# DLRM tower: six 1000-row embedding lookups moved to one-hot matmuls on the tensor engine, with the last tile's final two features split off as a late part

A Trainium2 kernel in raw Bass, reviewed for correctness before it was run.

## The reference

~~~python
import numpy as np
import jax
import jax.numpy as jnp
def _softmax(x, axis=-1):
    return jax.nn.softmax(x, axis=axis)
def _gelu(x):
    return jax.nn.gelu(x, approximate=True)
def _silu(x):
    return jax.nn.silu(x)
def _sigmoid(x):
    return jax.nn.sigmoid(x)
def _layernorm(x, axis=-1, eps=1e-05):
    m = jnp.mean(x, axis=axis, keepdims=True)
    v = jnp.var(x, axis=axis, keepdims=True)
    return (x - m) / jnp.sqrt(v + eps)
def _scatter_add(tgt, idx, src, axis=0):
    return tgt.at[idx].add(src)
def _segment_sum(src, seg, n):
    return jax.ops.segment_sum(src, seg, n)
kernel_name = 'mk_dlrm_tower_d1_rec_r8_167dae'
def setup_inputs(seed: int=0):
    np.random.seed(seed)
    _w = jnp.asarray
    def _rec_inputs():
        import jax
        import jax.numpy as jnp
        _tk = jax.random.key(seed)
        ids = jnp.stack([jax.random.randint(jax.random.fold_in(_tk, 200 + f), (512,), 0, v, jnp.int32) for f, v in enumerate([1000, 1000, 125000, 1000, 12500, 12500, 1000, 1250, 1000, 12500, 12500, 1000, 1000, 1250, 1000, 1000, 1000, 12500, 1000, 12500, 1000, 1250, 1250, 1250, 12500, 1250])], axis=1)
        tbl_0 = 0.05 * jax.random.normal(jax.random.fold_in(_tk, 500 + 0), (1000, 128), jnp.float32)
        tbl_1 = 0.05 * jax.random.normal(jax.random.fold_in(_tk, 500 + 1), (1000, 128), jnp.float32)
        tbl_2 = 0.05 * jax.random.normal(jax.random.fold_in(_tk, 500 + 2), (125000, 128), jnp.float32)
        tbl_3 = 0.05 * jax.random.normal(jax.random.fold_in(_tk, 500 + 3), (1000, 128), jnp.float32)
        tbl_4 = 0.05 * jax.random.normal(jax.random.fold_in(_tk, 500 + 4), (12500, 128), jnp.float32)
        tbl_5 = 0.05 * jax.random.normal(jax.random.fold_in(_tk, 500 + 5), (12500, 128), jnp.float32)
        tbl_6 = 0.05 * jax.random.normal(jax.random.fold_in(_tk, 500 + 6), (1000, 128), jnp.float32)
        tbl_7 = 0.05 * jax.random.normal(jax.random.fold_in(_tk, 500 + 7), (1250, 128), jnp.float32)
        tbl_8 = 0.05 * jax.random.normal(jax.random.fold_in(_tk, 500 + 8), (1000, 128), jnp.float32)
        tbl_9 = 0.05 * jax.random.normal(jax.random.fold_in(_tk, 500 + 9), (12500, 128), jnp.float32)
        tbl_10 = 0.05 * jax.random.normal(jax.random.fold_in(_tk, 500 + 10), (12500, 128), jnp.float32)
        tbl_11 = 0.05 * jax.random.normal(jax.random.fold_in(_tk, 500 + 11), (1000, 128), jnp.float32)
        tbl_12 = 0.05 * jax.random.normal(jax.random.fold_in(_tk, 500 + 12), (1000, 128), jnp.float32)
        tbl_13 = 0.05 * jax.random.normal(jax.random.fold_in(_tk, 500 + 13), (1250, 128), jnp.float32)
        tbl_14 = 0.05 * jax.random.normal(jax.random.fold_in(_tk, 500 + 14), (1000, 128), jnp.float32)
        tbl_15 = 0.05 * jax.random.normal(jax.random.fold_in(_tk, 500 + 15), (1000, 128), jnp.float32)
        tbl_16 = 0.05 * jax.random.normal(jax.random.fold_in(_tk, 500 + 16), (1000, 128), jnp.float32)
        tbl_17 = 0.05 * jax.random.normal(jax.random.fold_in(_tk, 500 + 17), (12500, 128), jnp.float32)
        tbl_18 = 0.05 * jax.random.normal(jax.random.fold_in(_tk, 500 + 18), (1000, 128), jnp.float32)
        tbl_19 = 0.05 * jax.random.normal(jax.random.fold_in(_tk, 500 + 19), (12500, 128), jnp.float32)
        tbl_20 = 0.05 * jax.random.normal(jax.random.fold_in(_tk, 500 + 20), (1000, 128), jnp.float32)
        tbl_21 = 0.05 * jax.random.normal(jax.random.fold_in(_tk, 500 + 21), (1250, 128), jnp.float32)
        tbl_22 = 0.05 * jax.random.normal(jax.random.fold_in(_tk, 500 + 22), (1250, 128), jnp.float32)
        tbl_23 = 0.05 * jax.random.normal(jax.random.fold_in(_tk, 500 + 23), (1250, 128), jnp.float32)
        tbl_24 = 0.05 * jax.random.normal(jax.random.fold_in(_tk, 500 + 24), (12500, 128), jnp.float32)
        tbl_25 = 0.05 * jax.random.normal(jax.random.fold_in(_tk, 500 + 25), (1250, 128), jnp.float32)
        _rk = jax.random.fold_in(_tk, 7)
        r_dense_features = -0.000520686 + 1.00062 * jax.random.normal(jax.random.fold_in(_rk, 101), (512, 128), jnp.float32)
        W_top1 = 0.0405887 * jax.random.normal(jax.random.fold_in(_tk, 801), (607, 512), jnp.float32)
        W_top2 = 0.0441942 * jax.random.normal(jax.random.fold_in(_tk, 802), (512, 256), jnp.float32)
        W_top3 = 0.0625 * jax.random.normal(jax.random.fold_in(_tk, 803), (256, 1), jnp.float32)
        b_top1 = jnp.zeros((512,), jnp.float32)
        b_top2 = jnp.zeros((256,), jnp.float32)
        return (r_dense_features, ids, tbl_0, tbl_1, tbl_2, tbl_3, tbl_4, tbl_5, tbl_6, tbl_7, tbl_8, tbl_9, tbl_10, tbl_11, tbl_12, tbl_13, tbl_14, tbl_15, tbl_16, tbl_17, tbl_18, tbl_19, tbl_20, tbl_21, tbl_22, tbl_23, tbl_24, tbl_25, W_top1, b_top1, W_top2, b_top2, W_top3)
    r_dense_features, ids, tbl_0, tbl_1, tbl_2, tbl_3, tbl_4, tbl_5, tbl_6, tbl_7, tbl_8, tbl_9, tbl_10, tbl_11, tbl_12, tbl_13, tbl_14, tbl_15, tbl_16, tbl_17, tbl_18, tbl_19, tbl_20, tbl_21, tbl_22, tbl_23, tbl_24, tbl_25, W_top1, b_top1, W_top2, b_top2, W_top3 = _rec_inputs()
    def _L0_rec_setup():
        import jax, jax.numpy as jnp
        import numpy as np
        NUM_SPARSE = 26
        EMBED_DIM = 128
        BATCH = 2048
        key = jax.random.key(seed)
        k1, k2 = jax.random.split(key)
        dense_features = jax.random.normal(k1, (BATCH, EMBED_DIM), dtype=jnp.float32)
        sparse_features = jax.random.normal(k2, (BATCH, NUM_SPARSE, EMBED_DIM), dtype=jnp.float32)
        return {'dense_features': dense_features, 'sparse_features': sparse_features}
    _L0_rec_all = _L0_rec_setup()
    _L0_rec_in = {k: v for k, v in _L0_rec_all.items() if k in ()}
    del _L0_rec_all
    return {'r_dense_features': r_dense_features, 'ids': ids, 'tbl_0': tbl_0, 'tbl_1': tbl_1, 'tbl_2': tbl_2, 'tbl_3': tbl_3, 'tbl_4': tbl_4, 'tbl_5': tbl_5, 'tbl_6': tbl_6, 'tbl_7': tbl_7, 'tbl_8': tbl_8, 'tbl_9': tbl_9, 'tbl_10': tbl_10, 'tbl_11': tbl_11, 'tbl_12': tbl_12, 'tbl_13': tbl_13, 'tbl_14': tbl_14, 'tbl_15': tbl_15, 'tbl_16': tbl_16, 'tbl_17': tbl_17, 'tbl_18': tbl_18, 'tbl_19': tbl_19, 'tbl_20': tbl_20, 'tbl_21': tbl_21, 'tbl_22': tbl_22, 'tbl_23': tbl_23, 'tbl_24': tbl_24, 'tbl_25': tbl_25, 'W_top1': W_top1, 'b_top1': b_top1, 'W_top2': W_top2, 'b_top2': b_top2, 'W_top3': W_top3}
def reference(r_dense_features, ids, tbl_0, tbl_1, tbl_2, tbl_3, tbl_4, tbl_5, tbl_6, tbl_7, tbl_8, tbl_9, tbl_10, tbl_11, tbl_12, tbl_13, tbl_14, tbl_15, tbl_16, tbl_17, tbl_18, tbl_19, tbl_20, tbl_21, tbl_22, tbl_23, tbl_24, tbl_25, W_top1, b_top1, W_top2, b_top2, W_top3):
    import jax
    import jax.numpy as jnp
    def _L0_rec_ref(dense_features, sparse_features):
        import jax, jax.numpy as jnp
        import numpy as np
        NUM_SPARSE = 26
        EMBED_DIM = 128
        BATCH = 2048
        F = NUM_SPARSE + 1
        combined = jnp.concatenate([dense_features[:, None, :], sparse_features], axis=1)
        interactions = jnp.einsum('bfd,bgd->bfg', combined, combined)
        iu, ju = jnp.triu_indices(F, k=1)
        interactions_flat = interactions[:, iu, ju]
        return jnp.concatenate([dense_features, interactions_flat], axis=1)
    e = jnp.stack([tbl_0[ids[:, 0]], tbl_1[ids[:, 1]], tbl_2[ids[:, 2]], tbl_3[ids[:, 3]], tbl_4[ids[:, 4]], tbl_5[ids[:, 5]], tbl_6[ids[:, 6]], tbl_7[ids[:, 7]], tbl_8[ids[:, 8]], tbl_9[ids[:, 9]], tbl_10[ids[:, 10]], tbl_11[ids[:, 11]], tbl_12[ids[:, 12]], tbl_13[ids[:, 13]], tbl_14[ids[:, 14]], tbl_15[ids[:, 15]], tbl_16[ids[:, 16]], tbl_17[ids[:, 17]], tbl_18[ids[:, 18]], tbl_19[ids[:, 19]], tbl_20[ids[:, 20]], tbl_21[ids[:, 21]], tbl_22[ids[:, 22]], tbl_23[ids[:, 23]], tbl_24[ids[:, 24]], tbl_25[ids[:, 25]]], axis=1)
    z = _L0_rec_ref(r_dense_features, e)
    z = z.reshape(z.shape[0], -1)
    h = jnp.concatenate([z, r_dense_features], axis=1)
    h = jnp.maximum(h @ W_top1 + b_top1, 0.0)
    h = jnp.maximum(h @ W_top2 + b_top2, 0.0)
    y = h @ W_top3
    return y
_drawn_inputs = setup_inputs
def setup_inputs(seed=0):
    import zlib
    import numpy as np
    out = dict(_drawn_inputs(seed))
    spreads = {'b_top1': (0.0, 0.1), 'b_top2': (0.0, 0.1)}
    factors = {}
    for name, (base, spread) in spreads.items():
        noise = np.random.default_rng([zlib.crc32(name.encode()), seed]).standard_normal(out[name].shape)
        drawn = base * np.exp(spread * noise) if base else spread * noise
        out[name] = jnp.asarray(drawn.astype(out[name].dtype))
    for name, factor in factors.items():
        out[name] = (out[name] * factor).astype(out[name].dtype)
    return out
~~~

## The kernel before

This version passed the check below.

~~~python
from contextlib import ExitStack
import numpy as np
import concourse.bass as bass
from concourse import mybir
P = 128
QUAD = 32
BATCH, DIM, SPARSE = 512, 128, 26
FEATS = SPARSE + 1
TILES = BATCH // P
SLOTS = P // 4
HID1, HID2 = 512, 256
N1, N2 = HID1 // P, HID2 // P
COLS = FEATS - 1
CHUNKS = -(-COLS // 4)
BANK = 512
SLOTS_PER_BANK = 16
GROUP = 4
FIELD_AT = list(range(FEATS))
GATHERED = list(range(1, FEATS))
GROUPS = [GATHERED[i:i + GROUP] for i in range(0, len(GATHERED), GROUP)]
def chunk_rows(c):
    return QUAD * (min(4, COLS - 4 * c) - 1) + FEATS
def tower(nc, dense, ids, tables, w_inter, w_dense, b1, w2, b2, w3, out):
    fp32, i32 = mybir.dt.float32, mybir.dt.int32
    ALU, ACT = mybir.AluOpType, mybir.ActivationFunctionType
    with ExitStack() as ctx:
        def sb(name, shape, dt=fp32):
            return ctx.enter_context(nc.sbuf_tensor(name, shape, dt))
        def pb(name, cols):
            return ctx.enter_context(nc.psum_tensor(name, [P, cols], fp32))
        def sem(name):
            return ctx.enter_context(nc.semaphore(name))
        ids_sb = sb("ids_sb", [P, TILES * SPARSE], i32)
        dense_sb = sb("dense_sb", [P, TILES, DIM])
        gathered = sb("gathered", [P, TILES, len(GATHERED), DIM])
        featT = sb("featT", [P, BATCH, FEATS])
        denseT = sb("denseT", [P, BATCH])
        zT = sb("zT", [P, CHUNKS, BATCH])
        w_inter_sb = sb("w_inter_sb", [P, CHUNKS, HID1])
        w_dense_sb = sb("w_dense_sb", [P, 2, HID1])
        w_dsum = sb("w_dsum", [P, HID1])
        w2_sb = sb("w2_sb", [P, N1, HID2])
        w3_sb = sb("w3_sb", [P, N2])
        b1_sb = sb("b1_sb", [P, N1])
        b2_sb = sb("b2_sb", [P, N2])
        h1 = sb("h1", [P, N1, P])
        h2 = sb("h2", [P, N2, P])
        y_sb = sb("y_sb", [1, BATCH])
        ident = sb("ident", [P, P])
        fill_ps = [pb(f"fill_ps{i}", BANK) for i in range(2)]
        gram_ps = [pb(f"gram_ps{i}", 2 * BANK) for i in range(2)]
        h1_ps = pb("h1_ps", BANK)
        h2_ps = pb("h2_ps", BANK)
        ids_in = sem("ids_in")
        dense_in = sem("dense_in")
        w_inter_in = sem("w_inter_in")
        w_dense_in = sem("w_dense_in")
        w2_in = sem("w2_in")
        small_in = sem("small_in")
        rows_in = [[sem(f"rows_in{t}_{g}") for g in range(len(GROUPS))] for t in range(TILES)]
        ident_zero = sem("ident_zero")
        ident_ready = sem("ident_ready")
        zT_zeroed = sem("zT_zeroed")
        dsum_ready = sem("dsum_ready")
        filled = [sem(f"filled{i}") for i in range(2)]
        fill_read = [sem(f"fill_read{i}") for i in range(2)]
        gram_ready = sem("gram_ready")
        z_dve = sem("z_dve")
        z_act = sem("z_act")
        h1_psum = sem("h1_psum")
        h1_ready = sem("h1_ready")
        h2_psum = sem("h2_psum")
        h2_ready = sem("h2_ready")
        y_psum = sem("y_psum")
        y_ready = sem("y_ready")
        out_done = sem("out_done")
        block = ctx.enter_context(nc.Block())
        def fill_no(t, g):
            return 1 + t * len(GROUPS) + g
        def fills_of_bank(bank, upto):
            return (upto - bank + 1) // 2
        def group_source(bank, g):
            n = len(GROUPS[g])
            return fill_ps[bank][:, 0:n * P].rearrange("d (f b) -> d b f", f=n)
        def group_target(t, g):
            first = GROUPS[g][0]
            return featT[:, t * P:(t + 1) * P, first:first + len(GROUPS[g])]
        def z_source(t, j, q):
            view = gram_ps[t % 2][QUAD * j:QUAD * j + FEATS, :].rearrange("i (k w) -> i k w", k=2)
            view = view[:, :, 0:SLOTS_PER_BANK * COLS].rearrange("i k (s g) -> i k s g", g=COLS)
            return view[:, :, :, q:COLS:4].rearrange("i k s c -> i c k s")
        def z_target(t, j, q):
            n = len(range(q, COLS, 4))
            b0 = t * P + j * SLOTS
            return zT[QUAD * q:QUAD * q + FEATS, 0:n, b0:b0 + SLOTS].rearrange("i c (k s) -> i c k s", k=2)
        @block.sync
        def _(sp):
            sp.dma_start(ids_sb[:, :], ids).then_inc(ids_in, 16)
            sp.dma_start(dense_sb[:, :, :], dense.rearrange("(t p) d -> p t d", p=P)).then_inc(dense_in, 16)
            sp.dma_start(w_inter_sb[:, :, :], w_inter).then_inc(w_inter_in, 16)
            sp.wait_ge(y_ready, TILES)
            sp.dma_start(out.rearrange("b a -> a b"), y_sb[:, :]).then_inc(out_done, 16)
            sp.wait_ge(out_done, 16)
        @block.gpsimd
        def _(pool):
            pool.memset(ident[:, :], 0.0).then_inc(ident_zero, 1)
            pool.wait_ge(ident_zero, 1)
            pool.affine_select(out=ident[:, :], in_=ident[:, :], compare_op=ALU.not_equal, fill=1.0,
                               base=0, pattern=[[-1, P]], channel_multiplier=1).then_inc(ident_ready, 1)
            pool.wait_ge(ids_in, 16)
            for t in range(TILES):
                for g, group in enumerate(GROUPS):
                    for pos in group:
                        table = FIELD_AT[pos] - 1
                        col = t * SPARSE + table
                        pool.indirect_dma_start(
                            out=gathered[:, t, pos - 1, :], out_offset=None, in_=tables[table],
                            in_offset=bass.IndirectOffsetOnAxis(ap=ids_sb[:, col:col + 1], axis=0),
                        ).then_inc(rows_in[t][g], 16)
        @block.scalar
        def _(act):
            act.dma_start(w_dense_sb[:, :, :], w_dense).then_inc(w_dense_in, 16)
            act.dma_start(w2_sb[:, :, :], w2.rearrange("(k p) n -> p k n", p=P)).then_inc(w2_in, 16)
            act.dma_start(w3_sb[:, :], w3).then_inc(small_in, 16)
            act.dma_start(b1_sb[:, :], b1).then_inc(small_in, 16)
            act.dma_start(b2_sb[:, :], b2).then_inc(small_in, 16)
            def fill_to_featT(t, g):
                n = fill_no(t, g)
                if n % 2 == 1:
                    act.wait_ge(filled[1], n // 2 + 1)
                    nc.scalar.activation(group_target(t, g), group_source(1, g), ACT.Copy) \
                        .then_inc(fill_read[1], 1)
            def hidden2(t):
                act.wait_ge(h2_psum, t + 1)
                for n in range(N2):
                    nc.scalar.activation(h2[:, n, :], h2_ps[:, n * P:(n + 1) * P], ACT.Relu,
                                         bias=b2_sb[:, n:n + 1]).then_inc(h2_ready, 1)
            for t in range(TILES):
                for g in range(len(GROUPS)):
                    fill_to_featT(t, g)
                    if t == 1 and g == 1:
                        act.wait_ge(small_in, 48)
                    if t > 0 and g == 2:
                        hidden2(t - 1)
                act.wait_ge(gram_ready, t + 1)
                if t == 0:
                    act.wait_ge(zT_zeroed, 1)
                for j in (2, 3):
                    for q in range(4):
                        nc.scalar.activation(z_target(t, j, q), z_source(t, j, q), ACT.Copy) \
                            .then_inc(z_act, 1)
            hidden2(TILES - 1)
        @block.vector
        def _(dve):
            nc.vector.memset(zT[:, :, :], 0.0).then_inc(zT_zeroed, 1)
            dve.wait_ge(filled[0], 1)
            nc.vector.tensor_copy(denseT[:, :], fill_ps[0][:, :])
            nc.vector.tensor_copy(featT[:, :, 0], fill_ps[0][:, :]).then_inc(fill_read[0], 1)
            dve.wait_ge(w_dense_in, 16)
            nc.vector.tensor_tensor(w_dsum[:, :], w_dense_sb[:, 0, :], w_dense_sb[:, 1, :], ALU.add) \
                .then_inc(dsum_ready, 1)
            def fill_to_featT(t, g):
                n = fill_no(t, g)
                if n % 2 == 0:
                    dve.wait_ge(filled[0], n // 2 + 1)
                    nc.vector.tensor_copy(group_target(t, g), group_source(0, g)).then_inc(fill_read[0], 1)
            def hidden1(t):
                dve.wait_ge(h1_psum, t + 1)
                for n in range(N1):
                    nc.vector.tensor_scalar(h1[:, n, :], h1_ps[:, n * P:(n + 1) * P], b1_sb[:, n:n + 1], 0.0,
                                            ALU.add, ALU.max).then_inc(h1_ready, 1)
            def scores(t):
                dve.wait_ge(y_psum, t + 1)
                nc.vector.tensor_copy(y_sb[0:1, t * P:(t + 1) * P], h2_ps[0:1, N2 * P:(N2 + 1) * P]) \
                    .then_inc(y_ready, 1)
            for t in range(TILES):
                for g in range(len(GROUPS)):
                    fill_to_featT(t, g)
                    if t == 1 and g == 1:
                        dve.wait_ge(small_in, 48)
                    if t > 0 and g == 1:
                        hidden1(t - 1)
                    if t > 0 and g == 3:
                        scores(t - 1)
                dve.wait_ge(gram_ready, t + 1)
                if t == 0:
                    dve.wait_ge(zT_zeroed, 1)
                for j in (0, 1):
                    for q in range(4):
                        nc.vector.tensor_copy(z_target(t, j, q), z_source(t, j, q)).then_inc(z_dve, 1)
            hidden1(TILES - 1)
            scores(TILES - 1)
        @block.tensor
        def _(pe):
            pe.wait_ge(ident_ready, 1)
            pe.wait_ge(dense_in, 16)
            for t in range(TILES):
                last = nc.tensor.transpose(fill_ps[0][:, t * P:(t + 1) * P], dense_sb[:, t, :], ident[:, :])
            last.then_inc(filled[0], 1)
            def fill(t, g):
                n = fill_no(t, g)
                pe.wait_ge(rows_in[t][g], 16 * len(GROUPS[g]))
                if n >= 2:
                    pe.wait_ge(fill_read[n % 2], n // 2)
                for i, pos in enumerate(GROUPS[g]):
                    last = nc.tensor.transpose(fill_ps[n % 2][:, i * P:(i + 1) * P],
                                               gathered[:, t, pos - 1, :], ident[:, :])
                last.then_inc(filled[n % 2], 1)
            def gram(t):
                for bank in range(2):
                    pe.wait_ge(fill_read[bank], fills_of_bank(bank, fill_no(t + 1, 0)))
                if t >= 2:
                    pe.wait_ge(z_dve, 8 * (t - 1))
                    pe.wait_ge(z_act, 8 * (t - 1))
                for s in range(SLOTS):
                    col = BANK * (s // SLOTS_PER_BANK) + COLS * (s % SLOTS_PER_BANK)
                    for j in range(4):
                        b = t * P + j * SLOTS + s
                        last = nc.tensor.matmul(gram_ps[t % 2][QUAD * j:QUAD * j + FEATS, col:col + COLS],
                                                featT[:, b, :], featT[:, b, 1:FEATS], start=True, stop=True)
                last.then_inc(gram_ready, 1)
            def layer1(t):
                tile = slice(t * P, (t + 1) * P)
                if t == 0:
                    pe.wait_ge(dsum_ready, 1)
                    pe.wait_ge(w_inter_in, 16)
                pe.wait_ge(z_dve, 8 * (t + 1))
                pe.wait_ge(z_act, 8 * (t + 1))
                if t > 0:
                    pe.wait_ge(h1_ready, N1 * t)
                for n in range(N1):
                    units = slice(n * P, (n + 1) * P)
                    nc.tensor.matmul(h1_ps[:, units], w_dsum[:, units], denseT[:, tile], start=True, stop=False)
                    for c in range(CHUNKS):
                        k = chunk_rows(c)
                        last = nc.tensor.matmul(h1_ps[:, units], w_inter_sb[0:k, c, units], zT[0:k, c, tile],
                                                start=False, stop=(c == CHUNKS - 1))
                last.then_inc(h1_psum, 1)
            def layer2(t):
                if t == 0:
                    pe.wait_ge(w2_in, 16)
                pe.wait_ge(h1_ready, N1 * (t + 1))
                if t > 0:
                    pe.wait_ge(y_ready, t)
                for n in range(N2):
                    for k in range(N1):
                        last = nc.tensor.matmul(h2_ps[:, n * P:(n + 1) * P], w2_sb[:, k, n * P:(n + 1) * P],
                                                h1[:, k, :], start=(k == 0), stop=(k == N1 - 1))
                last.then_inc(h2_psum, 1)
            def layer3(t):
                if t == 0:
                    pe.wait_ge(small_in, 48)
                pe.wait_ge(h2_ready, N2 * (t + 1))
                for k in range(N2):
                    last = nc.tensor.matmul(h2_ps[0:1, N2 * P:(N2 + 1) * P], w3_sb[:, k:k + 1], h2[:, k, :],
                                            start=(k == 0), stop=(k == N2 - 1))
                last.then_inc(y_psum, 1)
            for t in range(TILES):
                for g in range(len(GROUPS)):
                    fill(t, g)
                    if t > 0 and g == 0:
                        layer1(t - 1)
                    if t > 0 and g == 1:
                        layer2(t - 1)
                    if t > 0 and g == 2:
                        layer3(t - 1)
                gram(t)
            layer1(TILES - 1)
            layer2(TILES - 1)
            layer3(TILES - 1)
def first_layer_layout(w1):
    w = np.zeros((P, CHUNKS, HID1), w1.dtype)
    for g in range(1, FEATS):
        c, q = divmod(g - 1, 4)
        for i in range(g):
            lo, hi = sorted((FIELD_AT[i], FIELD_AT[g]))
            pair = lo * FEATS - lo * (lo + 1) // 2 + (hi - lo - 1)
            w[QUAD * q + i, c] = w1[DIM + pair]
    return w
def kernel(**inputs):
    import numpy as _np
    import concourse.bacc as _bacc
    from concourse import mybir as _mybir
    from concourse.bass_utils import run_bass_kernel_spmd as _run
    arr = {k: _np.ascontiguousarray(v) for k, v in inputs.items()}
    w1 = arr["W_top1"]
    data = {
        "dense": arr["r_dense_features"],
        "ids": _np.ascontiguousarray(arr["ids"].reshape(TILES, P, SPARSE).transpose(1, 0, 2).reshape(P, -1)),
        **{f"tbl_{n}": arr[f"tbl_{n}"] for n in range(SPARSE)},
        "w_inter": first_layer_layout(w1),
        "w_dense": _np.ascontiguousarray(_np.stack([w1[:DIM], w1[-DIM:]], axis=1)),
        "b1": _np.ascontiguousarray(arr["b_top1"].reshape(N1, P).T),
        "w2": arr["W_top2"],
        "b2": _np.ascontiguousarray(arr["b_top2"].reshape(N2, P).T),
        "w3": _np.ascontiguousarray(arr["W_top3"].reshape(N2, P).T),
    }
    nc = _bacc.Bacc("TRN2", target_bir_lowering=False, num_devices=1)
    ap = {k: nc.dram_tensor(k, v.shape, _mybir.dt.from_np(v.dtype), kind="ExternalInput").ap()
          for k, v in data.items()}
    out = nc.dram_tensor("scores", (BATCH, 1), _mybir.dt.float32, kind="ExternalOutput").ap()
    tower(nc, ap["dense"], ap["ids"], [ap[f"tbl_{n}"] for n in range(SPARSE)], ap["w_inter"], ap["w_dense"],
          ap["b1"], ap["w2"], ap["b2"], ap["w3"], out)
    r = _run(nc, [data], core_ids=[0])
    return r.results[0]["scores"]
~~~

## The change

Six tables of 1000 rows are loaded whole into SBUF and looked up by one-hot matmuls, which removes 24 of the 104 indirect DMAs. Each table is split into a float32r high part and a float32r remainder, so two fast matmuls per 125-row chunk keep close to fp32 accuracy. On the last batch tile, the pair products and first-layer sums that do not need the last two gathered features are computed early. A small late gram and one remaining chunk of the first layer finish the tile once those rows arrive.

~~~diff
--- before.py
+++ after.py
@@ -14,15 +14,25 @@
 CHUNKS = -(-COLS // 4)
 BANK = 512
 SLOTS_PER_BANK = 16
 GROUP = 4
-FIELD_AT = list(range(FEATS))
-GATHERED = list(range(1, FEATS))
-GROUPS = [GATHERED[i:i + GROUP] for i in range(0, len(GATHERED), GROUP)]
+ONEHOT_TABLES = (0, 1, 3, 6, 8, 11)
+ONEHOTS = len(ONEHOT_TABLES)
+ROWS = 1000
+RCHUNKS = 8
+RPARTS = ROWS // RCHUNKS
+FIELD_AT = [0] + [1 + n for n in ONEHOT_TABLES] + [1 + n for n in range(SPARSE) if n not in ONEHOT_TABLES]
+GATHERED = list(range(1 + ONEHOTS, FEATS))
+LATE = 2
+EARLY = FEATS - LATE
+GROUPS = [GATHERED[i:min(i + GROUP, len(GATHERED) - LATE)] for i in range(0, len(GATHERED) - LATE, GROUP)]
+GROUPS.append(GATHERED[-LATE:])
+LAST = TILES - 1
+LATE_GROUP = len(GROUPS) - 1
 def chunk_rows(c):
-    return QUAD * (min(4, COLS - 4 * c) - 1) + FEATS
-def tower(nc, dense, ids, tables, w_inter, w_dense, b1, w2, b2, w3, out):
-    fp32, i32 = mybir.dt.float32, mybir.dt.int32
+    return QUAD * (min(4, COLS - 4 * c) - 1) + FEATS - 1
+def tower(nc, dense, ids, oh_ids, tables, w_inter, w_dense, b1, w2, b2, w3, out):
+    fp32, fp32r, i32 = mybir.dt.float32, mybir.dt.float32r, mybir.dt.int32
     ALU, ACT = mybir.AluOpType, mybir.ActivationFunctionType
     with ExitStack() as ctx:
         def sb(name, shape, dt=fp32):
             return ctx.enter_context(nc.sbuf_tensor(name, shape, dt))
@@ -30,8 +40,15 @@
             return ctx.enter_context(nc.psum_tensor(name, [P, cols], fp32))
         def sem(name):
             return ctx.enter_context(nc.semaphore(name))
         ids_sb = sb("ids_sb", [P, TILES * SPARSE], i32)
+        oh_ids_sb = sb("oh_ids_sb", [RPARTS, ONEHOTS, BATCH], i32)
+        rowno_i = sb("rowno_i", [RPARTS, RCHUNKS], i32)
+        rowno = sb("rowno", [RPARTS, RCHUNKS])
+        table_sb = sb("table_sb", [RPARTS, 3, RCHUNKS * DIM])
+        table_hi = sb("table_hi", [RPARTS, 2, RCHUNKS * DIM], fp32r)
+        table_lo = sb("table_lo", [RPARTS, 2, RCHUNKS * DIM], fp32r)
+        onehot = sb("onehot", [RPARTS, RCHUNKS, BATCH], fp32r)
         dense_sb = sb("dense_sb", [P, TILES, DIM])
         gathered = sb("gathered", [P, TILES, len(GATHERED), DIM])
         featT = sb("featT", [P, BATCH, FEATS])
         denseT = sb("denseT", [P, BATCH])
@@ -52,8 +69,17 @@
         h1_ps = pb("h1_ps", BANK)
         h2_ps = pb("h2_ps", BANK)
         ids_in = sem("ids_in")
         dense_in = sem("dense_in")
+        table_in = [sem(f"table_in{k}") for k in range(ONEHOTS)]
+        oh_ids_in = [sem(f"oh_ids_in{k}") for k in range(ONEHOTS)]
+        rowno_int = sem("rowno_int")
+        rowno_ready = sem("rowno_ready")
+        hi_ready = sem("hi_ready")
+        lo_ready = sem("lo_ready")
+        ids_psum = sem("ids_psum")
+        onehot_ready = sem("onehot_ready")
+        onehot_used = sem("onehot_used")
         w_inter_in = sem("w_inter_in")
         w_dense_in = sem("w_dense_in")
         w2_in = sem("w2_in")
         small_in = sem("small_in")
@@ -64,8 +90,9 @@
         dsum_ready = sem("dsum_ready")
         filled = [sem(f"filled{i}") for i in range(2)]
         fill_read = [sem(f"fill_read{i}") for i in range(2)]
         gram_ready = sem("gram_ready")
+        late_ready = sem("late_ready")
         z_dve = sem("z_dve")
         z_act = sem("z_act")
         h1_psum = sem("h1_psum")
         h1_ready = sem("h1_ready")
@@ -75,36 +102,59 @@
         y_ready = sem("y_ready")
         out_done = sem("out_done")
         block = ctx.enter_context(nc.Block())
         def fill_no(t, g):
-            return 1 + t * len(GROUPS) + g
+            return 1 + ONEHOTS + t * len(GROUPS) + g
         def fills_of_bank(bank, upto):
             return (upto - bank + 1) // 2
+        def transposed(n):
+            return n // 2 + 1 - len([k for k in range(ONEHOTS) if (1 + k) % 2 == n % 2])
         def group_source(bank, g):
             n = len(GROUPS[g])
             return fill_ps[bank][:, 0:n * P].rearrange("d (f b) -> d b f", f=n)
         def group_target(t, g):
             first = GROUPS[g][0]
             return featT[:, t * P:(t + 1) * P, first:first + len(GROUPS[g])]
-        def z_source(t, j, q):
-            view = gram_ps[t % 2][QUAD * j:QUAD * j + FEATS, :].rearrange("i (k w) -> i k w", k=2)
+        def z_source(t, j, q, chunks, rows):
+            view = gram_ps[t % 2][QUAD * j:QUAD * j + rows, :].rearrange("i (k w) -> i k w", k=2)
             view = view[:, :, 0:SLOTS_PER_BANK * COLS].rearrange("i k (s g) -> i k s g", g=COLS)
-            return view[:, :, :, q:COLS:4].rearrange("i k s c -> i c k s")
-        def z_target(t, j, q):
-            n = len(range(q, COLS, 4))
+            return view[:, :, :, q:min(COLS, 4 * chunks):4].rearrange("i k s c -> i c k s")
+        def z_target(t, j, q, chunks, rows):
+            n = len(range(q, min(COLS, 4 * chunks), 4))
             b0 = t * P + j * SLOTS
-            return zT[QUAD * q:QUAD * q + FEATS, 0:n, b0:b0 + SLOTS].rearrange("i c (k s) -> i c k s", k=2)
+            return zT[QUAD * q:QUAD * q + rows, 0:n, b0:b0 + SLOTS].rearrange("i c (k s) -> i c k s", k=2)
+        late_ps = gram_ps[TILES % 2]
+        def late_source(j, e):
+            view = late_ps[QUAD * j:QUAD * j + FEATS - 1, 0:SLOTS * LATE]
+            return view.rearrange("i (s e) -> i s e", e=LATE)[:, :, e]
+        def late_target(j, e):
+            b0 = LAST * P + j * SLOTS
+            return zT[QUAD * e:QUAD * e + FEATS - 1, CHUNKS - 1, b0:b0 + SLOTS]
+        def oh_ids_ps(k):
+            return (h1_ps, h2_ps)[k % 2][0:RPARTS, :]
         @block.sync
         def _(sp):
+            def load_table(k):
+                if k >= 3:
+                    sp.wait_ge(hi_ready, k - 2)
+                    sp.wait_ge(lo_ready, k - 2)
+                rows = tables[ONEHOT_TABLES[k]].rearrange("(p c) d -> p (c d)", c=RCHUNKS)
+                sp.dma_start(table_sb[:, k % 3, :], rows).then_inc(table_in[k], 16)
             sp.dma_start(ids_sb[:, :], ids).then_inc(ids_in, 16)
             sp.dma_start(dense_sb[:, :, :], dense.rearrange("(t p) d -> p t d", p=P)).then_inc(dense_in, 16)
+            for k in range(ONEHOTS):
+                load_table(k)
             sp.dma_start(w_inter_sb[:, :, :], w_inter).then_inc(w_inter_in, 16)
+            sp.dma_start(w_dense_sb[:, :, :], w_dense).then_inc(w_dense_in, 16)
+            sp.dma_start(w2_sb[:, :, :], w2.rearrange("(k p) n -> p k n", p=P)).then_inc(w2_in, 16)
             sp.wait_ge(y_ready, TILES)
             sp.dma_start(out.rearrange("b a -> a b"), y_sb[:, :]).then_inc(out_done, 16)
             sp.wait_ge(out_done, 16)
         @block.gpsimd
         def _(pool):
             pool.memset(ident[:, :], 0.0).then_inc(ident_zero, 1)
+            pool.iota(rowno_i[:, :], pattern=[[1, RCHUNKS]], base=0, channel_multiplier=RCHUNKS) \
+                .then_inc(rowno_int, 1)
             pool.wait_ge(ident_zero, 1)
             pool.affine_select(out=ident[:, :], in_=ident[:, :], compare_op=ALU.not_equal, fill=1.0,
                                base=0, pattern=[[-1, P]], channel_multiplier=1).then_inc(ident_ready, 1)
             pool.wait_ge(ids_in, 16)
@@ -113,58 +163,90 @@
                     for pos in group:
                         table = FIELD_AT[pos] - 1
                         col = t * SPARSE + table
                         pool.indirect_dma_start(
-                            out=gathered[:, t, pos - 1, :], out_offset=None, in_=tables[table],
+                            out=gathered[:, t, pos - GATHERED[0], :], out_offset=None, in_=tables[table],
                             in_offset=bass.IndirectOffsetOnAxis(ap=ids_sb[:, col:col + 1], axis=0),
                         ).then_inc(rows_in[t][g], 16)
         @block.scalar
         def _(act):
-            act.dma_start(w_dense_sb[:, :, :], w_dense).then_inc(w_dense_in, 16)
-            act.dma_start(w2_sb[:, :, :], w2.rearrange("(k p) n -> p k n", p=P)).then_inc(w2_in, 16)
+            for k in range(ONEHOTS):
+                act.dma_start(oh_ids_sb[:, k, :], oh_ids[k].partition_broadcast(RPARTS)).then_inc(oh_ids_in[k], 16)
             act.dma_start(w3_sb[:, :], w3).then_inc(small_in, 16)
             act.dma_start(b1_sb[:, :], b1).then_inc(small_in, 16)
             act.dma_start(b2_sb[:, :], b2).then_inc(small_in, 16)
+            def onehot_to_featT(k):
+                n = 1 + k
+                if n % 2 == 1:
+                    act.wait_ge(onehot_used, RCHUNKS * (k + 1))
+                    nc.scalar.activation(featT[:, :, n], fill_ps[1][:, :], ACT.Copy) \
+                        .then_inc(fill_read[1], 1)
             def fill_to_featT(t, g):
                 n = fill_no(t, g)
                 if n % 2 == 1:
-                    act.wait_ge(filled[1], n // 2 + 1)
+                    act.wait_ge(filled[1], transposed(n))
                     nc.scalar.activation(group_target(t, g), group_source(1, g), ACT.Copy) \
                         .then_inc(fill_read[1], 1)
+            def products_to_zT(t, chunks, rows):
+                for j in (2, 3):
+                    for q in range(4):
+                        nc.scalar.activation(z_target(t, j, q, chunks, rows), z_source(t, j, q, chunks, rows),
+                                             ACT.Copy).then_inc(z_act, 1)
             def hidden2(t):
                 act.wait_ge(h2_psum, t + 1)
                 for n in range(N2):
                     nc.scalar.activation(h2[:, n, :], h2_ps[:, n * P:(n + 1) * P], ACT.Relu,
                                          bias=b2_sb[:, n:n + 1]).then_inc(h2_ready, 1)
+            for k in range(ONEHOTS):
+                act.wait_ge(oh_ids_in[k], 16)
+                if k >= 2:
+                    act.wait_ge(onehot_ready, RCHUNKS * (k - 1))
+                nc.scalar.activation(oh_ids_ps(k), oh_ids_sb[:, k, :], ACT.Copy).then_inc(ids_psum, 1)
+                act.wait_ge(table_in[k], 16)
+                if k >= 2:
+                    act.wait_ge(onehot_used, RCHUNKS * (k - 1))
+                nc.scalar.activation(table_hi[:, k % 2, :], table_sb[:, k % 3, :], ACT.Copy).then_inc(hi_ready, 1)
+                if k >= 2:
+                    onehot_to_featT(k - 2)
+            for k in range(max(0, ONEHOTS - 2), ONEHOTS):
+                onehot_to_featT(k)
             for t in range(TILES):
                 for g in range(len(GROUPS)):
+                    if t == LAST and g == LATE_GROUP:
+                        act.wait_ge(gram_ready, t + 1)
+                        products_to_zT(t, CHUNKS - 1, EARLY - 1)
                     fill_to_featT(t, g)
                     if t == 1 and g == 1:
                         act.wait_ge(small_in, 48)
                     if t > 0 and g == 2:
                         hidden2(t - 1)
-                act.wait_ge(gram_ready, t + 1)
-                if t == 0:
-                    act.wait_ge(zT_zeroed, 1)
-                for j in (2, 3):
-                    for q in range(4):
-                        nc.scalar.activation(z_target(t, j, q), z_source(t, j, q), ACT.Copy) \
-                            .then_inc(z_act, 1)
-            hidden2(TILES - 1)
+                if t < LAST:
+                    act.wait_ge(gram_ready, t + 1)
+                    if t == 0:
+                        act.wait_ge(zT_zeroed, 1)
+                    products_to_zT(t, CHUNKS, FEATS - 1)
+            act.wait_ge(late_ready, 1)
+            for j in (2, 3):
+                for e in range(LATE):
+                    nc.scalar.activation(late_target(j, e), late_source(j, e), ACT.Copy).then_inc(z_act, 1)
+            hidden2(LAST)
         @block.vector
         def _(dve):
-            nc.vector.memset(zT[:, :, :], 0.0).then_inc(zT_zeroed, 1)
-            dve.wait_ge(filled[0], 1)
-            nc.vector.tensor_copy(denseT[:, :], fill_ps[0][:, :])
-            nc.vector.tensor_copy(featT[:, :, 0], fill_ps[0][:, :]).then_inc(fill_read[0], 1)
-            dve.wait_ge(w_dense_in, 16)
-            nc.vector.tensor_tensor(w_dsum[:, :], w_dense_sb[:, 0, :], w_dense_sb[:, 1, :], ALU.add) \
-                .then_inc(dsum_ready, 1)
+            def onehot_to_featT(k):
+                n = 1 + k
+                if n % 2 == 0:
+                    dve.wait_ge(onehot_used, RCHUNKS * (k + 1))
+                    nc.vector.tensor_copy(featT[:, :, n], fill_ps[0][:, :]).then_inc(fill_read[0], 1)
             def fill_to_featT(t, g):
                 n = fill_no(t, g)
                 if n % 2 == 0:
-                    dve.wait_ge(filled[0], n // 2 + 1)
+                    dve.wait_ge(filled[0], transposed(n))
                     nc.vector.tensor_copy(group_target(t, g), group_source(0, g)).then_inc(fill_read[0], 1)
+            def products_to_zT(t, chunks, rows):
+                for j in (0, 1):
+                    for q in range(4):
+                        nc.vector.tensor_copy(z_target(t, j, q, chunks, rows), z_source(t, j, q, chunks, rows)) \
+                            .then_inc(z_dve, 1)
             def hidden1(t):
                 dve.wait_ge(h1_psum, t + 1)
                 for n in range(N1):
                     nc.vector.tensor_scalar(h1[:, n, :], h1_ps[:, n * P:(n + 1) * P], b1_sb[:, n:n + 1], 0.0,
@@ -172,71 +254,130 @@
             def scores(t):
                 dve.wait_ge(y_psum, t + 1)
                 nc.vector.tensor_copy(y_sb[0:1, t * P:(t + 1) * P], h2_ps[0:1, N2 * P:(N2 + 1) * P]) \
                     .then_inc(y_ready, 1)
+            dve.wait_ge(rowno_int, 1)
+            nc.vector.tensor_copy(rowno[:, :], rowno_i[:, :]).then_inc(rowno_ready, 1)
+            dve.wait_ge(rowno_ready, 1)
+            for k in range(ONEHOTS):
+                dve.wait_ge(ids_psum, k + 1)
+                for c in range(RCHUNKS):
+                    if k > 0:
+                        dve.wait_ge(onehot_used, RCHUNKS * (k - 1) + c + 1)
+                    nc.vector.tensor_scalar(onehot[:, c, :], oh_ids_ps(k), rowno[:, c:c + 1], None,
+                                            ALU.is_equal).then_inc(onehot_ready, 1)
+                    if c == 0:
+                        dve.wait_ge(hi_ready, k + 1)
+                        nc.vector.tensor_tensor(table_lo[:, k % 2, :], table_sb[:, k % 3, :],
+                                                table_hi[:, k % 2, :].bitcast(fp32), ALU.subtract) \
+                            .then_inc(lo_ready, 1)
+                if k == 0:
+                    dve.wait_ge(filled[0], 1)
+                    nc.vector.tensor_copy(denseT[:, :], fill_ps[0][:, :])
+                    nc.vector.tensor_copy(featT[:, :, 0], fill_ps[0][:, :]).then_inc(fill_read[0], 1)
+                if k >= 1:
+                    onehot_to_featT(k - 1)
+            onehot_to_featT(ONEHOTS - 1)
+            nc.vector.memset(zT[:, :, :], 0.0).then_inc(zT_zeroed, 1)
+            dve.wait_ge(w_dense_in, 16)
+            nc.vector.tensor_tensor(w_dsum[:, :], w_dense_sb[:, 0, :], w_dense_sb[:, 1, :], ALU.add) \
+                .then_inc(dsum_ready, 1)
             for t in range(TILES):
                 for g in range(len(GROUPS)):
+                    if t == LAST and g == LATE_GROUP:
+                        dve.wait_ge(gram_ready, t + 1)
+                        products_to_zT(t, CHUNKS - 1, EARLY - 1)
                     fill_to_featT(t, g)
                     if t == 1 and g == 1:
                         dve.wait_ge(small_in, 48)
                     if t > 0 and g == 1:
                         hidden1(t - 1)
                     if t > 0 and g == 3:
                         scores(t - 1)
-                dve.wait_ge(gram_ready, t + 1)
-                if t == 0:
-                    dve.wait_ge(zT_zeroed, 1)
-                for j in (0, 1):
-                    for q in range(4):
-                        nc.vector.tensor_copy(z_target(t, j, q), z_source(t, j, q)).then_inc(z_dve, 1)
-            hidden1(TILES - 1)
-            scores(TILES - 1)
+                if t < LAST:
+                    dve.wait_ge(gram_ready, t + 1)
+                    if t == 0:
+                        dve.wait_ge(zT_zeroed, 1)
+                    products_to_zT(t, CHUNKS, FEATS - 1)
+            dve.wait_ge(late_ready, 1)
+            for j in (0, 1):
+                for e in range(LATE):
+                    nc.vector.tensor_copy(late_target(j, e), late_source(j, e)).then_inc(z_dve, 1)
+            hidden1(LAST)
+            scores(LAST)
         @block.tensor
         def _(pe):
-            pe.wait_ge(ident_ready, 1)
-            pe.wait_ge(dense_in, 16)
-            for t in range(TILES):
-                last = nc.tensor.transpose(fill_ps[0][:, t * P:(t + 1) * P], dense_sb[:, t, :], ident[:, :])
-            last.then_inc(filled[0], 1)
+            def lookup(k):
+                n = 1 + k
+                if n >= 2:
+                    pe.wait_ge(fill_read[n % 2], n // 2)
+                pe.wait_ge(lo_ready, k + 1)
+                pe.wait_ge(hi_ready, k + 1)
+                for c in range(RCHUNKS):
+                    rows = slice(c * DIM, (c + 1) * DIM)
+                    pe.wait_ge(onehot_ready, RCHUNKS * k + c + 1)
+                    nc.tensor.matmul(fill_ps[n % 2][:, :], table_hi[:, k % 2, rows], onehot[:, c, :],
+                                     start=(c == 0), stop=False)
+                    last = nc.tensor.matmul(fill_ps[n % 2][:, :], table_lo[:, k % 2, rows], onehot[:, c, :],
+                                            start=False, stop=(c == RCHUNKS - 1))
+                    last.then_inc(onehot_used, 1)
             def fill(t, g):
                 n = fill_no(t, g)
                 pe.wait_ge(rows_in[t][g], 16 * len(GROUPS[g]))
-                if n >= 2:
-                    pe.wait_ge(fill_read[n % 2], n // 2)
+                pe.wait_ge(fill_read[n % 2], n // 2)
                 for i, pos in enumerate(GROUPS[g]):
                     last = nc.tensor.transpose(fill_ps[n % 2][:, i * P:(i + 1) * P],
-                                               gathered[:, t, pos - 1, :], ident[:, :])
+                                               gathered[:, t, pos - GATHERED[0], :], ident[:, :])
                 last.then_inc(filled[n % 2], 1)
-            def gram(t):
+            def fills_in_featT(upto):
                 for bank in range(2):
-                    pe.wait_ge(fill_read[bank], fills_of_bank(bank, fill_no(t + 1, 0)))
+                    pe.wait_ge(fill_read[bank], fills_of_bank(bank, upto))
+            def gram(t, rows, cols):
                 if t >= 2:
                     pe.wait_ge(z_dve, 8 * (t - 1))
                     pe.wait_ge(z_act, 8 * (t - 1))
                 for s in range(SLOTS):
                     col = BANK * (s // SLOTS_PER_BANK) + COLS * (s % SLOTS_PER_BANK)
                     for j in range(4):
                         b = t * P + j * SLOTS + s
-                        last = nc.tensor.matmul(gram_ps[t % 2][QUAD * j:QUAD * j + FEATS, col:col + COLS],
-                                                featT[:, b, :], featT[:, b, 1:FEATS], start=True, stop=True)
+                        last = nc.tensor.matmul(gram_ps[t % 2][QUAD * j:QUAD * j + rows, col:col + cols],
+                                                featT[:, b, 0:rows], featT[:, b, 1:1 + cols],
+                                                start=True, stop=True)
                 last.then_inc(gram_ready, 1)
-            def layer1(t):
+            def late_gram():
+                pe.wait_ge(z_dve, 8 * LAST)
+                pe.wait_ge(z_act, 8 * LAST)
+                for s in range(SLOTS):
+                    for j in range(4):
+                        b = LAST * P + j * SLOTS + s
+                        last = nc.tensor.matmul(late_ps[QUAD * j:QUAD * j + FEATS - 1, s * LATE:(s + 1) * LATE],
+                                                featT[:, b, 0:FEATS - 1], featT[:, b, EARLY:FEATS],
+                                                start=True, stop=True)
+                last.then_inc(late_ready, 1)
+            def layer1(t, chunks):
                 tile = slice(t * P, (t + 1) * P)
+                for n in range(N1):
+                    units = slice(n * P, (n + 1) * P)
+                    if chunks[0] == 0:
+                        nc.tensor.matmul(h1_ps[:, units], w_dsum[:, units], denseT[:, tile], start=(n == 0),
+                                         stop=False, skip_group_check=True)
+                    for c in chunks:
+                        k = chunk_rows(c)
+                        last = nc.tensor.matmul(h1_ps[:, units], w_inter_sb[0:k, c, units], zT[0:k, c, tile],
+                                                start=False, stop=(c == CHUNKS - 1), skip_group_check=True)
+                return last
+            def layer1_of(t):
                 if t == 0:
                     pe.wait_ge(dsum_ready, 1)
                     pe.wait_ge(w_inter_in, 16)
                 pe.wait_ge(z_dve, 8 * (t + 1))
                 pe.wait_ge(z_act, 8 * (t + 1))
                 if t > 0:
                     pe.wait_ge(h1_ready, N1 * t)
-                for n in range(N1):
-                    units = slice(n * P, (n + 1) * P)
-                    nc.tensor.matmul(h1_ps[:, units], w_dsum[:, units], denseT[:, tile], start=True, stop=False)
-                    for c in range(CHUNKS):
-                        k = chunk_rows(c)
-                        last = nc.tensor.matmul(h1_ps[:, units], w_inter_sb[0:k, c, units], zT[0:k, c, tile],
-                                                start=False, stop=(c == CHUNKS - 1))
-                last.then_inc(h1_psum, 1)
+                if t < LAST:
+                    layer1(t, range(CHUNKS)).then_inc(h1_psum, 1)
+                else:
+                    layer1(t, range(CHUNKS - 1))
             def layer2(t):
                 if t == 0:
                     pe.wait_ge(w2_in, 16)
                 pe.wait_ge(h1_ready, N1 * (t + 1))
@@ -254,21 +395,38 @@
                 for k in range(N2):
                     last = nc.tensor.matmul(h2_ps[0:1, N2 * P:(N2 + 1) * P], w3_sb[:, k:k + 1], h2[:, k, :],
                                             start=(k == 0), stop=(k == N2 - 1))
                 last.then_inc(y_psum, 1)
+            pe.wait_ge(ident_ready, 1)
+            pe.wait_ge(dense_in, 16)
+            for t in range(TILES):
+                last = nc.tensor.transpose(fill_ps[0][:, t * P:(t + 1) * P], dense_sb[:, t, :], ident[:, :])
+            last.then_inc(filled[0], 1)
+            for k in range(ONEHOTS):
+                lookup(k)
             for t in range(TILES):
                 for g in range(len(GROUPS)):
+                    if t == LAST and g == LATE_GROUP:
+                        fills_in_featT(fill_no(t, g))
+                        gram(t, EARLY - 1, EARLY - 1)
+                        layer1_of(t)
                     fill(t, g)
                     if t > 0 and g == 0:
-                        layer1(t - 1)
+                        layer1_of(t - 1)
                     if t > 0 and g == 1:
                         layer2(t - 1)
                     if t > 0 and g == 2:
                         layer3(t - 1)
-                gram(t)
-            layer1(TILES - 1)
-            layer2(TILES - 1)
-            layer3(TILES - 1)
+                if t < LAST:
+                    fills_in_featT(fill_no(t + 1, 0))
+                    gram(t, FEATS - 1, FEATS - 1)
+            fills_in_featT(fill_no(TILES, 0))
+            late_gram()
+            pe.wait_ge(z_dve, 8 * TILES + 2 * LATE)
+            pe.wait_ge(z_act, 8 * TILES + 2 * LATE)
+            layer1(LAST, [CHUNKS - 1]).then_inc(h1_psum, 1)
+            layer2(LAST)
+            layer3(LAST)
 def first_layer_layout(w1):
     w = np.zeros((P, CHUNKS, HID1), w1.dtype)
     for g in range(1, FEATS):
         c, q = divmod(g - 1, 4)
@@ -287,8 +445,9 @@
     data = {
         "dense": arr["r_dense_features"],
         "ids": _np.ascontiguousarray(arr["ids"].reshape(TILES, P, SPARSE).transpose(1, 0, 2).reshape(P, -1)),
         **{f"tbl_{n}": arr[f"tbl_{n}"] for n in range(SPARSE)},
+        "oh_ids": _np.ascontiguousarray(arr["ids"][:, list(ONEHOT_TABLES)].T),
         "w_inter": first_layer_layout(w1),
         "w_dense": _np.ascontiguousarray(_np.stack([w1[:DIM], w1[-DIM:]], axis=1)),
         "b1": _np.ascontiguousarray(arr["b_top1"].reshape(N1, P).T),
         "w2": arr["W_top2"],
@@ -298,8 +457,8 @@
     nc = _bacc.Bacc("TRN2", target_bir_lowering=False, num_devices=1)
     ap = {k: nc.dram_tensor(k, v.shape, _mybir.dt.from_np(v.dtype), kind="ExternalInput").ap()
           for k, v in data.items()}
     out = nc.dram_tensor("scores", (BATCH, 1), _mybir.dt.float32, kind="ExternalOutput").ap()
-    tower(nc, ap["dense"], ap["ids"], [ap[f"tbl_{n}"] for n in range(SPARSE)], ap["w_inter"], ap["w_dense"],
+    tower(nc, ap["dense"], ap["ids"], ap["oh_ids"], [ap[f"tbl_{n}"] for n in range(SPARSE)], ap["w_inter"], ap["w_dense"],
           ap["b1"], ap["w2"], ap["b2"], ap["w3"], out)
     r = _run(nc, [data], core_ids=[0])
     return r.results[0]["scores"]
~~~

## The check

The check is the build for the chip, then a run in the instruction-level simulator with its race detector on. The run must end, and the outputs must be finite and agree with the reference within bounds. The ways it can end:

A. it passes
B. a data race: two accesses to the same memory (SBUF, PSUM or DRAM) that nothing orders, a PSUM bank conflict among them
C. a semaphore race: a wait that different increments can meet, or an increment or clear that is not ordered with a wait and can change what the wait sees
D. deadlock or hang: instructions wait on each other for ever, whether the build finds the cycle, the simulator stops, or the run times out
E. NaN or inf turns up in an output or on the way
F. wrong values: finite, but they differ from the reference by more than the check allows
G. a read of memory that was never written or still holds another tile's data, or an access out of bounds
H. the build refuses the kernel: no space, an operand or instruction that the hardware rules do not allow, or a check of the builder such as low-precision accumulation
I. the chip stops the program with an error

## The review, before the run

**Fill numbering.** Dense is fill 0, the one-hots are fills 1–6, and `fill_no(t, g)` is 7+6t+g, ending at 30.
- Even numbers are read only by VectorE and odd only by ScalarE, so each `fill_read[i]` has one incrementer.
- `fill` waits `n // 2`: for n=7 that is 3 (fills 1, 3, 5), for n=8 it is 4.
- `transposed(7)`=1, `transposed(8)`=2 and `transposed(30)`=13, matching the `filled` counts, which leave out the one-hots.
- `fills_in_featT(30)` waits 15/15 and `fills_in_featT(31)` waits 16/15. Both are exact.

**One-hot pipeline.**
- `onehot[:, c, :]` is rewritten after `onehot_used >= 8(k-1)+c+1`, which is the previous table's use of that chunk.
- `table_hi[k%2]` waits `onehot_used >= 8(k-1)`, so lookup k-2 is finished. `table_lo[k%2]` is covered by the stronger c=0 wait.
- `table_sb[k%3]` is reloaded after `hi_ready` and `lo_ready >= k-2`, so both readers of k-3 are done.
- The ids in `h1_ps`/`h2_ps` are replaced after `onehot_ready >= 8(k-1)`, when VectorE has finished k-2. The other bank is the one then being read.
- `onehot_used` sits on the second matmul of each pair, and PE completes in order.

**Deadlock.** Walking k=0..5 finds no cycle.
- Lookup 1 needs the dense copy, which VectorE does after k=0.
- Lookup 2 needs ScalarE's copy of lookup 0, which waits only for `onehot_used >= 8`.
- Lookups 3, 4 and 5 need copies made at the end of VectorE k=2, ScalarE k=4 and VectorE k=4. Each of these waits on earlier lookups only.
- The weight loads behind `load_table(5)` are not needed by any step that it waits for.

**Last tile.**
- PE issues `gram(3)`, then `layer1_of(3)`, then `fill(3,5)`. VectorE and ScalarE do the early products before the late fill, so the order agrees.
- `z_dve` and `z_act` reach 24, 32 and then 36. The waits are 24 in `late_gram`, 32 in `layer1_of`, and `8 * TILES + 2 * LATE` = 36.
- `late_ps` is `gram_ps[0]`, last read for tile 2.
- Features 25 and 26 map to chunk 6, q=0 and 1, which is `late_target`.
- The early product covers g≤24 with rows 0–23. Rows 24–25 of those chunks stay zero from the memset and have zero weights.
- `h1_psum` still totals 4.

**First-layer accumulation.** Only n=0 carries `start`.
- The Trainium skill's PSUM page says that a first matmul clears the written bits of the whole bank over the quadrants written. The n=1..3 columns are therefore overwritten even with ids or NaN beneath.
- Chunk 6 adds later, with nothing else touching `h1_ps` between. The reader of the previous tile is ordered by `h1_ready >= 12`.

**Layout.**
- Row 8p+c lies at partition p, chunk c, which matches the iota.
- `FIELD_AT` permutes the features, and `first_layer_layout` sorts each pair back to its original index.
- `chunk_rows` is 122 and 58, covering i≤25.
- `gathered` is indexed by `pos - GATHERED[0]`, 0 to 19.

**Space.** The SBUF total is about 202,750 bytes per partition. The Trainium skill's SBUF page gives about 208 KiB (212,992 bytes) usable, so it fits with roughly 10 KB to spare. PSUM stays at eight banks, and semaphores number about 68.

**Bank conflicts.** Late reads split by quadrant: VectorE takes j=0,1 and ScalarE takes j=2,3, as the ordinary product reads do.

**Numerics.** The one-hot values are exact, and ids below 1000 are exact in fp32. High part plus remainder recovers nearly full precision. Even a high part alone would give a small relative error.

**Least trusted place.** The float32r path depends on builder rules: K=125, 128 output partitions, N=512, `.bitcast(fp32)` as a VectorE input, and float32r outputs from ScalarE and VectorE. Every matmul operand there is produced as float32r, with unit step and even sizes. The `skip_group_check=True` accumulation comes second.

Chances: A 80%, B 4%, C 2%, D 2%, E 1%, F 4%, G 1%, H 5%, I 1%.

Forecast: A

## The result

The version passed the check.

## An earlier try

An earlier version of this change deadlocked:

~~~text
DeadlockException: Deadlock detected!
simulate(): machine quiescent with 7 timeline(s) still parked — deadlock:
  core 0 I-1830: parked on SemWait { wait: SyncWait { sync_type: semaphore, id: 96, ant_name: Some("barrier_Pool_Activation_PE_DVE_SP_gather"), wait_mode: sem_ge_imm, wait_value: Some(4), wait_reg: None }, receive_overhead_ns: 8 }
  core 0 I-347: parked on SemWait { wait: SyncWait { sync_type: semaphore, id: 154, ant_name: Some("filled1"), wait_mode: sem_ge_imm, wait_value: Some(1), wait_reg: None }, receive_overhead_ns: 8 }
  core 0 I-349: parked on DeviceAcquire { device: Engine { engine: Activation, component: WAIT_STAGE }, role: OTHER, parts: DeviceParts { mask: 65535, mode: 0 } }
  core 0 I-507: parked on SemWait { wait: SyncWait { sync_type: semaphore, id: 153, ant_name: Some("filled0"), wait_mode: sem_ge_imm, wait_value: Some(2), wait_reg: None }, receive_overhead_ns: 7 }
  core 0 I-509: parked on DeviceAcquire { device: Engine { engine: DVE, component: WAIT_STAGE }, role: OTHER, parts: DeviceParts { mask: 65535, mode: 0 } }
[cut]
~~~

From that version to this one:

~~~diff
--- before.py
+++ after.py
@@ -106,6 +106,8 @@
             return 1 + ONEHOTS + t * len(GROUPS) + g
         def fills_of_bank(bank, upto):
             return (upto - bank + 1) // 2
+        def transposed(n):
+            return n // 2 + 1 - len([k for k in range(ONEHOTS) if (1 + k) % 2 == n % 2])
         def group_source(bank, g):
             n = len(GROUPS[g])
             return fill_ps[bank][:, 0:n * P].rearrange("d (f b) -> d b f", f=n)
@@ -175,13 +177,13 @@
             def onehot_to_featT(k):
                 n = 1 + k
                 if n % 2 == 1:
-                    act.wait_ge(filled[1], n // 2 + 1)
+                    act.wait_ge(onehot_used, RCHUNKS * (k + 1))
                     nc.scalar.activation(featT[:, :, n], fill_ps[1][:, :], ACT.Copy) \
                         .then_inc(fill_read[1], 1)
             def fill_to_featT(t, g):
                 n = fill_no(t, g)
                 if n % 2 == 1:
-                    act.wait_ge(filled[1], n // 2 + 1)
+                    act.wait_ge(filled[1], transposed(n))
                     nc.scalar.activation(group_target(t, g), group_source(1, g), ACT.Copy) \
                         .then_inc(fill_read[1], 1)
             def products_to_zT(t, chunks, rows):
@@ -232,12 +234,12 @@
             def onehot_to_featT(k):
                 n = 1 + k
                 if n % 2 == 0:
-                    dve.wait_ge(filled[0], n // 2 + 1)
+                    dve.wait_ge(onehot_used, RCHUNKS * (k + 1))
                     nc.vector.tensor_copy(featT[:, :, n], fill_ps[0][:, :]).then_inc(fill_read[0], 1)
             def fill_to_featT(t, g):
                 n = fill_no(t, g)
                 if n % 2 == 0:
-                    dve.wait_ge(filled[0], n // 2 + 1)
+                    dve.wait_ge(filled[0], transposed(n))
                     nc.vector.tensor_copy(group_target(t, g), group_source(0, g)).then_inc(fill_read[0], 1)
             def products_to_zT(t, chunks, rows):
                 for j in (0, 1):
@@ -318,7 +320,6 @@
                     last = nc.tensor.matmul(fill_ps[n % 2][:, :], table_lo[:, k % 2, rows], onehot[:, c, :],
                                             start=False, stop=(c == RCHUNKS - 1))
                     last.then_inc(onehot_used, 1)
-                return last
             def fill(t, g):
                 n = fill_no(t, g)
                 pe.wait_ge(rows_in[t][g], 16 * len(GROUPS[g]))
~~~

## Why

**Lookup handshake.** The earlier try decides this place.

In both versions, PE code order is the dense transposes, then `lookup(0)` to `lookup(5)`, then `fill(0, 0)`. The only increments of `filled` sit on the dense transposes (`filled[0]`) and in `fill`. In a lookup, the only increment is `last.then_inc(onehot_used, 1)`.

In the earlier try, ScalarE at k=2 reached `onehot_to_featT(0)`, n=1, and waited `filled[1]` for 1. The first increment of `filled[1]` comes from `fill(0, 0)`, n=7. Before that, `lookup(2)`, n=3, waits `fill_read[1]` for 1, and that increment comes from ScalarE's copy behind its own wait. PE and ScalarE therefore wait on each other.

VectorE at k=2 reached `onehot_to_featT(1)`, n=2, and waited `filled[0]` for 2, while only the dense fill had counted. The parked waits match: `filled1` for 1 and `filled0` for 2. PE's own line is not in the part shown, so its place is counted from the code.

Two edits remove the hang, the first by breaking this cycle and the second by correcting the later targets:
- `act.wait_ge(onehot_used, RCHUNKS * (k + 1))` and its VectorE twin wait on a count that the lookup itself raises. The eighth pair of lookup k brings it to 8(k+1).
- `transposed(n)` removes the three one-hot fills per bank from the later targets. It gives 1 for n=7, 2 for n=8 and 13 for n=30, which equals the increments. The old `n // 2 + 1` would ask for 4 at n=7, when only one had come.

**Buffer reuse in the lookups.** `onehot[:, c, :]` is rewritten after `dve.wait_ge(onehot_used, RCHUNKS * (k - 1) + c + 1)`. The same wait at c=0 covers `table_lo[k % 2]`, last read by lookup k-2. `table_hi` has its own wait for `RCHUNKS * (k - 1)`. `table_sb` is reloaded only after both readers of table k-3. A `table_hi` target one table lower would let a new high part land under a running matmul (not run).

**First-layer bank in the last tile.** Chunk 6 is added after all four column blocks have been opened in one bank. `start=(n == 0)` keeps that sound: the first matmul clears the bank's written bits, and each later block overwrites its own clear columns and sets their bits.

With `start=True` for every n, opening block 1 would clear the bits of block 0, and so on. The late chunk would then replace the sums of blocks 0 to 2 instead of adding (not run). The Trainium skill's "PSUM — Partial Sum Buffer" states this rule.

**Order in the last tile.** On PE, `layer1_of(t)` stands before `fill(t, g)` at the late group, and it waits `z_dve` for 32. On VectorE, the early products stand before `fill_to_featT(t, g)`, whose fill is n=30. Swapped on VectorE, it would wait for a fill that PE issues only after those products (not run). The counts are 24, 32 and 36, and `8 * TILES + 2 * LATE` is 36.

**Unwritten rows.** Early products write rows 0 to 23 of each quadrant, and other tiles write rows 0 to 25. The matmuls read up to 122 partitions. The `zT` memset fills the gaps, and the weights there are zero.

**What is not settled.** The pass gives no error margin, so it does not show how much the low part contributes or how float32r rounds. No run isolates `skip_group_check`, the first-layer flag or the buffer waits.

## On a chip

The pass leaves open how closely the chip's float32r copies, subtraction and matmuls match the simulator; nothing shown gives float32r's precision. The accumulation with `start` only on the first block rests on trn2 measurements in the PSUM page, and ScalarE and VectorE read the product banks in different quadrants, which that page says does not collide.

## The review in hindsight

The forecast was right. The deciding step was the walk through the lookups, above all "Lookup 2 needs ScalarE's copy of lookup 0, which waits only for `onehot_used >= 8`", together with the check that `transposed` leaves the one-hots out of the `filled` counts. The first is where the earlier try stopped; by the code, the old counts would have stopped it next, at n=7 and n=8 (not run).

The first-layer step was also sound. It would have been stronger had it said why `start` must not be set for every block: the late chunk would overwrite three of the four sums.

One claim has no support: "Even a high part alone would give a small relative error." Neither the code nor a page gives float32r's precision, and the pass used both parts.

The least trust went to builder rules for float32r. The build accepted them, and the earlier try with the same matmuls had already reached simulation.

## What to carry to other kernels

When a new kind of producer joins a numbered ring of buffers, list which instructions really increment each semaphore and recompute every later target, because a target derived from the ring number counts producers that may never signal. Then walk the first trips engine by engine in code order. When an accumulation in a shared PSUM bank is split so that part arrives later, check that no other block's opening matmul in that bank and quadrant clears the written bits in between.
